# A change to a kernel

A Trainium2 kernel in Tile. Each change is traced through the code before it is run; then its result is given, and at the end why.

## The inputs

The reference program's inputs, by name, type and shape:

~~~text
x: float32 [32, 128, 512]
ctx_2048: float32 [32, 128, 512]
mask_Bx1xSxS2_ff0: float32 [32, 1, 128, 128]
L0_xattn_Wq: float32 [512, 512]
L0_xattn_bq: float32 [512]
L0_xattn_Wk: float32 [512, 128]
L0_xattn_bk: float32 [128]
L0_xattn_Wv: float32 [512, 128]
L0_xattn_bv: float32 [128]
L0_xattn_Wo: float32 [512, 512]
L0_xattn_bo: float32 [512]
L0_xattn_gamma: float32 [512]
L0_xattn_beta: float32 [512]
L1_xattn_ln1_w: float32 [512]
L1_xattn_ln1_b: float32 [512]
L1_xattn_ln2_w: float32 [512]
L1_xattn_ln2_b: float32 [512]
L1_xattn_maa_x: float32 [512]
L1_xattn_maa_w1: float32 [512, 160]
L1_xattn_maa_w2: float32 [5, 32, 512]
L1_xattn_maa_stack: float32 [5, 512]
L1_xattn_time_decay: float32 [512]
L1_xattn_decay_w1: float32 [512, 64]
L1_xattn_decay_w2: float32 [64, 512]
L1_xattn_faaaa: float32 [32, 16]
L1_xattn_Wr: float32 [512, 512]
L1_xattn_Wk: float32 [512, 512]
L1_xattn_Wv: float32 [512, 512]
L1_xattn_Wg: float32 [512, 512]
L1_xattn_Wo: float32 [512, 512]
L1_xattn_gn_w: float32 [512]
L1_xattn_gn_b: float32 [512]
L1_xattn_ffn_maa_k: float32 [512]
L1_xattn_ffn_maa_r: float32 [512]
L1_xattn_ffn_Wk: float32 [512, 512]
L1_xattn_ffn_Wr: float32 [512, 512]
L1_xattn_ffn_Wv: float32 [512, 512]
~~~

## The kernel

This version passes the check below. Parts that the changes do not touch are left out, as marked.

~~~python
from contextlib import ExitStack
from functools import partial
import concourse.bass as bass
import concourse.tile as tile
from concourse import mybir
from concourse._compat import with_exitstack
F32 = mybir.dt.float32
AF = mybir.ActivationFunctionType
ALU = mybir.AluOpType
AX = mybir.AxisListType
PSUM = bass.MemoryType.PSUM
P = 128
B = 32
T = 128
E = 512
KC = E // P
G = 2
N = G * T
NG = B // G
S = 16
HC = P // S
# ... lines 22 to 24 left out
SWITCH = 0.17
WHEN = {}
def place(name):
    parts = name.split("_")
    at = next((i for i in range(1, len(parts)) if parts[i].isdigit()), None)
    if at is None or at == len(parts) - 1 and parts[0] == "pprev":
        return 0, parts[0]
    return int(parts[at]), " ".join(parts[:at] + parts[at + 1 :])
class Cell:
    def __init__(self, tag, shape, name, t=None):
        self.tag, self.shape, self.name, self.t = tag, shape, name, t
        self.group, self.key = place(name) if tag else (0, None)
        self.uses = []
    def __call__(self):
        return self.t
class Step:
    def __init__(self, eng, work, fn, due, mode):
        self.eng, self.work, self.fn, self.due, self.mode = eng, work, fn, due, mode
        self.before, self.behind, self.fresh = set(), [], []
# ... lines 44 to 49 stand in the diff
        self.pools, self.steps, self.begun, self.turns = {}, [], {}, True
    def tag(self, name, bufs, space=None):
        kw = {} if space is None else {"space": space}
        pool = self.ctx.enter_context(self.tc.tile_pool(name=name, bufs=bufs, **kw))
        self.pools[name] = (pool, bufs, [])
    def cell(self, tag, shape, name):
        return Cell(tag, shape, name)
    def add(self, eng, work, fn, r=(), w=(), due=0.0, mode="full", of=None, move=0.0):
        s = Step(eng, work, fn, due, mode)
        names = [c if isinstance(c, tuple) else (c, "") for c in tuple(w) + tuple(r)]
        at = place(of) if of else next((c.group, f"{c.key} {p}".strip()) for c, p in names if c.key)
        s.move = move
        s.group, s.key = at[0], f"{eng} {at[1]}"
        s.due = s.group + WHEN.get(s.key, due - s.group)
        for cells, writes in ((r, False), (w, True)):
            for c in cells:
                c, part = c if isinstance(c, tuple) else (c, None)
                if writes and c.t is None and c not in s.fresh:
                    s.fresh.append(c)
                for p0, w0, s0 in c.uses:
                    if (writes or w0) and s0 is not s and s0.end is None and (p0 is None or part is None or p0 == part):
                        s.before.add(s0)
                c.uses.append((part, writes, s))
        for s0 in s.before:
            s0.behind.append(s)
        self.steps.append(s)
        return s
    def _places(self, s):
        at, gone, taken = 0.0, [], {}
# ... lines 79 to 85 stand in the diff
            pool, bufs, live = self.pools[c.tag]
            taken[c.tag] = taken.get(c.tag, 0) + 1
            if len(live) + taken[c.tag] <= bufs:
                continue
            best = None
            for o in live:
# ... lines 92 to 97 left out
            at = max(at, best[0] + 0.1)
            gone.append(best[1])
        return at, gone
    def _turns(self):
# ... lines 102 to 105 left out
        for s in self.steps:
            for c in s.fresh:
                by_tag.setdefault(c.tag, {}).setdefault(c, []).append(s.due)
        self.begun = {tag: 0 for tag in by_tag}
        for cells in by_tag.values():
            for i, c in enumerate(sorted(cells, key=lambda c: min(cells[c]))):
                c.turn = i
    def give_out(self):
        self.turns and self._turns()
# ... lines 115 to 117 left out
        for s in self.steps:
            if not s.before:
                ready[s.eng].append(s)
        todo, mode, wire = len(self.steps), "full", 0.0
        line, first = sorted([s for s in self.steps if s.eng != "SP"], key=lambda s: s.due), 0
        while todo:
# ... lines 124 to 126 left out
            for e, ss in ready.items():
                pick = None
                for s in ss:
                    if s.eng != "SP" and s.due > line[first].due + self.AHEAD:
                        continue
                    at = free[e]
                    for s0 in s.before:
                        at = max(at, s0.end + (0.0 if s0.eng == e else self.AFTER[s0.eng]))
# ... lines 135 to 137 left out
                    at = max(at, room)
# ... lines 139 to 145 left out
            _, at, s = best
            turn = SWITCH if s.eng == "PE" and s.mode != mode else 0.0
            if s.eng == "PE":
                mode = s.mode
            for c in self._places(s)[1]:
                self.pools[c.tag][2].remove(c)
            for c in s.fresh:
                if c.t is None:
                    pool, bufs, live = self.pools[c.tag]
# ... lines 155 to 171 left out
def mm(n, times=1, share=1):
    return times * max(0.00084 * n, 0.1) * 2 / share
def dve(n, per=1.06):
    return 0.14 + per * n / 1000
def act(n):
    return 0.19 + 0.8 * n / 1000
def pool_(n):
    return 0.08 + 2.3 * n / 1000
def flat(t):
    return t.rearrange("p b t -> p (b t)")
def whole(t):
    return t.rearrange("p c b t -> p (c b t)")
def mat(t):
    return t.rearrange("p d h -> p (d h)")
@with_exitstack
def xattn_rwkv_kernel(
# ... lines 188 to 200 left out
    rows: bass.AP,
    cols: bass.AP,
# ... lines 203 to 214 left out
    consts: bass.AP,
    evens: bass.AP,
    out: bass.AP,
):
    nc = tc.nc
    cp = ctx.enter_context(tc.tile_pool(name="cp", bufs=1))
    dram = ctx.enter_context(tc.tile_pool(name="dram", bufs=1, space=bass.MemoryType.DRAM))
    ident = cp.tile([P, P], F32, name="ident")
    col = cp.tile([P, NV, KC], F32, name="col")
    eps = cp.tile([P, 1], F32, name="eps")
    power = cp.tile([P, 1], F32, name="power")
    prevT = cp.tile([P, KC, B, 2], F32, name="prevT")
    nc.sync.dma_start(ident, consts[:, 35, :])
    nc.sync.dma_start(col, cols)
    nc.vector.memset(eps, 1e-5)
    nc.gpsimd.memset(power, -0.5)
    def load_w(w, width, name, pool, eng):
        t = pool.tile([P, KC, width], F32, name=name)
        eng.dma_start(t, w.rearrange("(c p) m -> p c m", p=P))
# ... lines 234 to 240 stand in the diff
        def stats():
            nc.vector.bn_stats(st(), x())
            nc.vector.bn_aggr(mv(), st())
            nc.vector.tensor_scalar_mul(mv()[:, 0:1], mv()[:, 0:1], -1.0)
        def root():
            nc.gpsimd.tensor_scalar_add(sd()[:, 0:1], mv()[:, 1:2], epsv)
            nc.gpsimd.tensor_tensor(sd()[:, 0:1], sd()[:, 0:1], power, ALU.pow)
# ... lines 248 to 285 stand in the diff
        wa = sa.enter_context(tc.tile_pool(name="wa", bufs=1))
        wt = sa.enter_context(tc.tile_pool(name="wt", bufs=3))
        pl = Plan(sa, tc)
# ... lines 289 to 295 stand in the diff
        pl.tag("sc", 1, PSUM)
        pl.tag("po", 1, PSUM)
        pl.tag("g", 3, PSUM)
        wq = load_w(Wq, E, "wq", wa, nc.scalar)
        wk = load_w(Wk, P, "wk", wa, nc.sync)
        wv = load_w(Wv, P, "wv", wa, nc.sync)
        wo = load_w(Wo0, E, "wo", wa, nc.scalar)
        bk_sb = wa.tile([P, 1], F32, name="bk_sb")
        nc.sync.dma_start(bk_sb, bk)
        ev = wa.tile([P, 2], F32, name="ev")
        nc.sync.dma_start(ev, evens)
        bv_bc = wa.tile([P, P], F32, name="bv_bc")
        nc.sync.dma_start(bv_bc, bv.broadcast_to([P, P]))
        row_bc = wa.tile([P, 3, E], F32, name="row_bc")
        for i in range(3):
            nc.sync.dma_start(row_bc[:, i, :], rows[i : i + 1, :].broadcast_to([P, E]))
        prev_sb = wa.tile([2 * B, E], F32, name="prev_sb")
# ... lines 313 to 330 stand in the diff
                "PE",
                0.1,
                lambda c=c, pt=pt: nc.tensor.transpose(
                    pt()[:, : 2 * B], prev_sb[:, c * P : (c + 1) * P], ident[: 2 * B, : 2 * B]
                ),
                w=[pt],
                due=1.5,
            )
            pl.add(
                "DVE",
                0.2,
                lambda c=c, pt=pt: nc.vector.tensor_copy(prevT[:, c].rearrange("p b r -> p (b r)"), pt()[:, : 2 * B]),
                r=[pt],
                due=1.5,
            )
        def attend(gr):
# ... lines 347 to 351 left out
            for b in range(G):
                bb = gr * G + b
                add("SP", 0.7, lambda b=b, bb=bb: nc.sync.dma_start(xs[b](), x[bb]), w=[xs[b]], due=D - 1.0, move=1.5)
                add(
                    "SP",
# ... lines 357 to 359 left out
                    move=2.0,
                    due=D - 1.0,
                )
                add("SP", 0.7, lambda b=b, bb=bb: nc.sync.dma_start(ms[b](), mask[bb]), w=[ms[b]], due=D - 0.9, move=0.5)
            xT = pl.cell("xT", [P, KC, G, T], f"xT_{gr}")
            for b in range(G):
                pt = pl.cell("g", [P, KC, T], f"pxT_{gr}_{b}")
                def turn(b=b, pt=pt):
# ... lines 368 to 450 left out
            for b in range(G):
                po = pl.cell("po", [P, 4, T], f"po_{gr}_{b}")
                sm = pl.cell("sm", [T, 32], f"sm_{gr}_{b}")
                for gp in range(2):
# ... lines 455 to 457 left out
                    def scores(b=b, gp=gp, sc=sc):
                        for g in range(2):
                            for j in range(4):
                                at = slice(32 * j, 32 * j + 32)
                                nc.tensor.matmul(
                                    sc()[:, j, g].rearrange("p e s -> p (e s)"),
                                    qT()[at, 2 * gp + g, b, :],
                                    kT()[at, b].rearrange("p e s -> p (e s)"),
# ... lines 466 to 468 left out
                    add("PE", mm(N, 8, 4), scores, r=[(qT, 2 * gp), (qT, 2 * gp + 1), kT], w=[sc], due=due, mode="rows")
                    pTs = []
                    for jp in range(2):
                        pr = pl.cell("pr", [T, 8, T], f"pr_{n}_{jp}")
                        mx = pl.cell("mx", [T, 8], f"mx_{n}_{jp}")
                        add(
                            "DVE",
                            dve(1024),
                            lambda b=b, sc=sc, jp=jp, pr=pr: nc.vector.tensor_tensor(
                                pr(),
                                sc()[:, 2 * jp : 2 * jp + 2].rearrange("p j g e s -> p (j g e) s"),
                                ms[b]().unsqueeze(1).broadcast_to([T, 8, T]),
# ... lines 481 to 483 left out
                            w=[pr],
                            due=due,
                        )
                        add(
                            "DVE",
                            dve(1024),
                            lambda pr=pr, mx=mx: nc.vector.tensor_reduce(mx(), pr(), AX.X, ALU.max, negate=True),
                            r=[pr],
                            w=[mx],
                            due=due + 0.01,
                        )
                        for i in range(2):
                            j = 2 * jp + i
# ... lines 497 to 524 stand in the diff
                                nc.tensor.matmul(
                                    po()[32 * j : 32 * j + 32, 2 * gp : 2 * gp + 2, :],
                                    v2()[:, b, j, e].rearrange("p f d -> p (f d)"),
                                    pTs[j]()[:, :, e, :],
                                    start=(e == 0),
                                    stop=(e == 1),
                                )
                    add("PE", mm(N, 8, 4), weigh, r=[v2] + pTs, w=[(po, gp)], due=due, mode="cols")
# ... lines 533 to 569 stand in the diff
                add("SP", 0.7, lambda z=z, bb=bb: nc.sync.dma_start(x1d[bb], z()), r=[z], w=[x1c[bb]], due=due, move=1.5)
        for gr in range(NG):
            attend(gr)
        with tc.manual_schedule():
            pl.give_out()
        w1 = load_w(maa_w1, 160, "w1", cp, nc.scalar)
        w2 = cp.tile([P, E], F32, name="w2")
        nc.scalar.dma_start(w2, maa_w2[0:P, :])
        wd1 = load_w(decay_w1, 64, "wd1", cp, nc.scalar)
        wd2 = cp.tile([P, E], F32, name="wd2")
        nc.scalar.dma_start(wd2[0:64], decay_w2)
        for at in (64, 96):
            nc.scalar.dma_start(wd2[at : at + 32], maa_w2[P:160, :])
        wk1 = load_w(WkT, E, "wk1", cp, nc.scalar)
        wr1 = load_w(WrT, E, "wr1", cp, nc.scalar)
        wo1 = cp.tile([P, KC, E], F32, name="wo1")
        for d in range(S):
            nc.scalar.dma_start(
                wo1[d * HC : (d + 1) * HC], WoT.rearrange("(c h d) m -> d h c m", h=HC, d=S)[d]
            )
        wv1 = cp.tile([P, KC, E], F32, name="wv1")
        wg1 = cp.tile([P, KC, E], F32, name="wg1")
        for src, dst, n in ((WvT, wv1, "v"), (WgT, wg1, "g")):
            for half in range(2):
                tmp = wt.tile([P, 2, E], F32, tag="wtmp", name=f"wtmp_{n}{half}")
                nc.scalar.dma_start(
                    tmp, src.rearrange("(c p) m -> p c m", p=P)[:, 2 * half : 2 * half + 2, :]
                )
                for c in range(2):
                    nc.gpsimd.tensor_copy(
                        dst[:, 2 * half + c].rearrange("p (c d h) -> p c d h", d=S, h=HC),
                        tmp[:, c].rearrange("p (c h d) -> p c d h", h=HC, d=S),
                    )
        fv = load_w(fWvT, E, "fv", cp, nc.scalar)
# ... lines 604 to 606 left out
        rows3 = wa.tile([P, 3, P], F32, name="rows3")
        gcol = cp.tile([P, 2, KC], F32, name="gcol")
        for d in range(S):
            at = slice(d * HC, (d + 1) * HC)
            by_d = consts.rearrange("(h d) n m -> d h n m", d=S)[d]
            nc.scalar.dma_start(rows3[at], by_d[:, 32:35, :])
            nc.scalar.dma_start(
                gcol[at], cols.rearrange("(h d) v c -> d h v c", d=S)[d][:, GNW : GNB + 1, :]
            )
        same_t = wa.tile([P, P], F32, name="same")
        nc.scalar.dma_start(same_t, consts[:, 33, :])
        heads8 = same_t.rearrange("p (h d) -> p h d", d=S)[:, :, 0]
        give = cp.tile([P, 4, 4, HC], F32, name="give")
        nc.vector.memset(give, 0.0)
        for dd in range(4):
            nc.vector.tensor_copy(give[:, dd, dd, :], heads8)
        share = cp.tile([P, KC, S, HC], F32, name="share")
        for c in range(KC):
            nc.vector.tensor_scalar_mul(
                share[:, c], heads8.unsqueeze(1).broadcast_to([P, S, HC]), col[:, U, c : c + 1]
# ... lines 627 to 643 stand in the diff
    pl.tag("g", 3, PSUM)
    add, cell = pl.add, pl.cell
    kx, vx, vd = [], [], []
    for i in range(2):
        t = fix.tile([P, KC, G, T], F32, name=f"kx{i}")
        kx.append(Cell(None, None, f"kx{i}", t=t))
        t = fix.tile([P, KC, 1 + N], F32, name=f"vx{i}")
        nc.gpsimd.memset(t, 0.0)
        vx.append(Cell(None, None, f"vx{i}", t=t))
        vd.append([])
# ... lines 654 to 663 stand in the diff
        nc.vector.memset(t[:, 2 * i : 2 * i + 2], 0.0)
    w4 = Cell(None, None, "w4", t=t)
    def shift(zs, gr, which, wcol, bcol, row, due):
        xn = cell("xn", [P, KC, G, T + 1], f"xn{which}_{gr}")
        sx = cell("sx", [P, KC, G, T], f"sx{which}_{gr}")
        add(
            "ACT",
            0.2,
            lambda: nc.scalar.copy(xn()[:, :, :, 0], prevT[:, :, gr * G : (gr + 1) * G, row]),
            r=zs,
# ... lines 674 to 676 left out
        for c2 in range(0, KC, 2):
            pt = cell("g", [P, 2, G, T], f"pxn{which}_{gr}_{c2}")
            def turn(c2=c2, pt=pt):
                for i in range(2):
                    for b in range(G):
                        nc.tensor.transpose(pt()[:, i, b], zs[b]()[:, (c2 + i) * P : (c2 + i + 1) * P], ident)
            add("PE", 0.43, turn, r=zs, w=[pt], due=due, mode="turn")
            for i in range(2):
                c = c2 + i
                add(
                    "ACT",
                    0.56,
                    lambda c=c, i=i, pt=pt: nc.scalar.activation(
                        xn()[:, c, :, 1:], pt()[:, i], AF.Identity, bias=col[:, bcol, c : c + 1], scale=col[:, wcol, c : c + 1]
                    ),
                    r=[pt],
# ... lines 693 to 695 left out
        for c in range(0, KC, 2):
            add(
                "POOL",
# ... lines 699 to 738 left out
    def project(w, src, m0, m, name, due, to=0):
        pp = cell("g", [P, E], name)
# ... lines 741 to 748 left out
        pp = cell("g", [P, 2, N], name)
# ... lines 750 to 761 left out
    def by_token(src, b, w, name, due):
        pp = cell("g", [P, E], name)
        for c2 in range(0, KC, 2):
            def go(c2=c2):
                for c in (c2, c2 + 1):
                    nc.tensor.matmul(
                        pp(),
                        src()[:, c, b, :],
                        (w() if isinstance(w, Cell) else w)[:, c, :],
# ... lines 771 to 773 left out
            add("PE", mm(E, 2), go, r=[(src, c2), (src, c2 + 1)] + weights(w), w=[pp], due=due)
# ... lines 775 to 777 left out
    def rows_of(gr, which):
        xs = [cell("x" + which, [T, E], f"x1{which}_{gr}_{b}") for b in range(G)]
        for b in range(G):
            bb = gr * G + b
            add("SP", 0.7, lambda b=b, bb=bb: nc.sync.dma_start(xs[b](), x1d[bb]), r=[x1c[bb]], w=[xs[b]], due=gr - 2.0, move=1.5)
        return xs
    def load1(gr):
        g = Group()
        g.gr = gr
        g.xt = rows_of(gr, "t")
        g.st = cell("s0", [P, G, KC, S], f"s0_{gr}")
        for b in range(G):
            bb = gr * G + b
            add(
                "SP",
                0.7,
                lambda b=b, bb=bb: nc.sync.dma_start(
                    g.st()[:, b],
                    s0[bb].rearrange("r e -> (r e)").rearrange("(c p d) -> p c d", c=KC, d=S),
                ),
                w=[(g.st, b)],
                move=2.0,
                due=gr - 1.5,
            )
        return g
    def front(g):
        gr = g.gr
# ... lines 805 to 821 stand in the diff
        hd = cell("hd", [P, N], f"hd_{gr}")
        pp0 = project(w1, xx, 0, P, f"ph0_{gr}", D + 0.15)
        add("ACT", act(N), lambda: nc.scalar.activation(h0(), pp0()[:, :N], AF.Tanh), r=[pp0], w=[h0], due=D + 0.15)
        def x5s(ids, due):
            ts = {i: cell("x5", [P, KC, G, T], f"x5_{gr}_{i}") for i in ids}
            for c2 in range(0, KC, 2):
                if ids[0] < 4:
                    pps = {i: cell("g", [P, 2, N], f"px5_{gr}_{i}_{c2}") for i in ids}
                    at = {(i, c2 + c): (pps[i], c, 32 * i) for i in ids for c in range(2)}
                elif c2 == 0:
                    pps = {c: cell("g", [P, 2, N], f"px5_{gr}_4_{c}") for c in range(2)}
                    at = {(4, c): (pps[c % 2], c // 2, 64 + 32 * (c % 2)) for c in range(KC)}
                wi, hi = (w2, h0) if ids[0] < 4 else (wd2, hd)
                def go(at=at, wi=wi, hi=hi):
                    for (i, c), (pp, half, lo) in sorted(at.items(), key=lambda a: a[0][1]):
# ... lines 837 to 843 left out
                if ids[0] < 4 or c2 == 0:
                    add("PE", mm(N, len(at) // 2), go, r=[hi], w=list(pps.values()), due=due, mode="rows")
                for i in ids:
                    for c in range(c2, c2 + 2):
                        pp, half, _ = at[i, c]
                        add(
                            "DVE",
                            0.48,
                            lambda i=i, c=c, pp=pp, half=half: nc.vector.scalar_tensor_tensor(
                                flat(ts[i]()[:, c]),
# ... lines 854 to 857 left out
                                ALU.mult,
# ... lines 859 to 863 left out
                    add(
                        "POOL",
                        pool_(512),
                        lambda i=i, c2=c2: nc.gpsimd.tensor_add(
                            ts[i]()[:, c2 : c2 + 2].rearrange("p c b t -> p (c b) t"),
                            ts[i]()[:, c2 : c2 + 2].rearrange("p c b t -> p (c b) t"),
                            xn()[:, c2 : c2 + 2, :, 1:].rearrange("p c b t -> p (c b) t"),
                        ),
                        r=[(xn, c2), (xn, c2 + 1)],
                        w=[(ts[i], c2), (ts[i], c2 + 1)],
# ... lines 874 to 876 left out
        def heads(src, w, dst, off, tag, due):
            for c in range(0, KC, 2):
                pp = project2(w, src, c, f"p{tag}_{gr}_{c}", due)
                add(
                    "ACT",
                    act(512),
                    lambda c=c, pp=pp: nc.scalar.copy(
                        (dst()[:, c : c + 2, off:] if off else dst()[:, c : c + 2].rearrange("p c b t -> p c (b t)")), pp()
                    ),
                    r=[pp],
                    w=[(dst, c), (dst, c + 1)],
                    due=due,
                )
        xw, xk = x5s((1, 0), D + 0.25)
# ... lines 891 to 907 stand in the diff
        heads(xv, wv1, g.v, 1, "v", D + 0.6)
        g.vd = vd[gr % 2]
        for c in range(KC):
            def store(c=c):
                for j in range(4):
# ... lines 913 to 915 left out
            add("SP", 2.6, store, r=[(g.v, c)], w=[g.vd[c]], of=f"vd_{gr}_{c}", due=D + 0.6, move=1.0)
        g.r = cell("r", [P, KC, G, T], f"r_{gr}")
        g.rk = [cell("rk", [P, 2, G, T], f"rk_{gr}_{i}") for i in range(2)]
        for c in range(0, KC, 2):
            pp = project2(wr1, xr, c, f"pr_{gr}_{c}", D + 0.7)
            add(
                "ACT",
                act(512),
                lambda c=c, pp=pp: nc.scalar.copy(whole(g.r()[:, c : c + 2]), pp().rearrange("p c n -> p (c n)")),
# ... lines 925 to 928 left out
            add(
                "DVE",
                dve(512),
                lambda c=c, pp=pp: nc.vector.tensor_tensor(
# ... lines 933 to 935 left out
                    ALU.mult,
# ... lines 937 to 942 left out
        g.gt = cell("gt", [P, KC, G, T], f"gt_{gr}")
        for c in range(0, KC, 2):
            pp = project2(wg1, xg, c, f"pg_{gr}_{c}", D + 0.85)
            both = [(g.gt, c), (g.gt, c + 1)]
            add(
                "ACT",
                act(512),
                lambda c=c, pp=pp: nc.scalar.activation(
                    whole(g.gt()[:, c : c + 2]), pp().rearrange("p c n -> p (c n)"), AF.Tanh, scale=0.5
                ),
                r=[pp],
                w=both,
                due=D + 0.85,
            )
            def gates(c=c, pp=pp):
                gc = whole(g.gt()[:, c : c + 2])
                nc.vector.scalar_tensor_tensor(gc, gc, 1.0, pp().rearrange("p c n -> p (c n)"), ALU.add, ALU.mult)
            add("DVE", dve(512), gates, r=[pp], w=both, due=D + 0.85)
        g.ew = cell("ew", [P, KC, G, T], f"ew_{gr}")
        for c2 in range(0, KC, 2):
            pp = cell("g", [P, 2, N], f"pew_{gr}_{c2}")
            def decays(c2=c2, pp=pp):
                for i in range(2):
                    nc.tensor.matmul(
                        pp()[:, i], wd2[0:64, (c2 + i) * P : (c2 + i + 1) * P], hd()[0:64], start=True, stop=True
                    )
            add("PE", mm(N, 2), decays, r=[hd], w=[pp], due=D + 0.95, mode="rows")
            for i in range(2):
                c = c2 + i
                add(
                    "ACT",
                    0.48,
                    lambda c=c, i=i, pp=pp: nc.scalar.activation(
                        flat(g.ew()[:, c]), pp()[:, i], AF.Exp, bias=col[:, TD, c : c + 1]
                    ),
                    r=[pp],
                    w=[(g.ew, c)],
                    due=D + 0.95,
                )
# ... lines 982 to 988 stand in the diff
            k, v, r = g.k, g.v, g.r
            add(
                "ACT",
                act(1016),
                lambda c=c: nc.scalar.activation(
                    w4()[:, :, :, 1:T],
                    g.ew()[:, c, :, 0 : T - 1].unsqueeze(1).broadcast_to([P, 4, G, T - 1]),
# ... lines 996 to 1000 left out
                of=f"w4_{n}",
# ... lines 1002 to 1005 left out
            add(
                "PE",
                mm(N),
                lambda c=c, pd=pd: nc.tensor.matmul(pd()[:, :N], mat(share[:, c]), flat(g.rk[c // 2]()[:, c % 2]), start=True, stop=True),
# ... lines 1010 to 1013 left out
            add(
                "DVE",
                dve(N),
                lambda c=c, own=own, pd=pd: nc.vector.tensor_tensor(
                    own(), pd()[:, :N].rearrange("p (b t) -> p b t", b=G), v()[:, c, 1:].rearrange("p (b t) -> p b t", b=G), ALU.mult
# ... lines 1019 to 1025 left out
            for dd in range(4):
                due = D + 0.06 * dd
                q, e = dd // 2, dd % 2
                if e == 0:
                    kv = cell("kv", [P, 2, 4, G, T], f"kv_{n}_{q}")
# ... lines 1031 to 1064 left out
                ar = cell("ar", [P, 4, N], f"ar_{n}_{dd}")
                tiles.append(ar)
                add(
                    "DVE",
                    2.3,
                    lambda kv=kv, a=a, e=e: nc.vector.tensor_tensor_scan(
                        a().rearrange("p j b t -> p (j b t)"),
                        w4().rearrange("p j b t -> p (j b t)"),
                        kv()[:, e].rearrange("p j b t -> p (j b t)"),
                        0.0,
                        ALU.mult,
                        ALU.add,
                    ),
                    r=[(kv, e), w4],
# ... lines 1079 to 1081 left out
                add(
                    "DVE",
                    dve(1024),
                    lambda c=c, a=a, ar=ar: nc.vector.tensor_tensor(
                        ar(),
                        a().rearrange("p j b t -> p j (b t)"),
                        flat(r()[:, c]).unsqueeze(1).broadcast_to([P, 4, N]),
                        ALU.mult,
                    ),
                    r=[a, (r, c)],
                    w=[ar],
# ... lines 1093 to 1096 left out
                def read_out(d0=dd - 1, tiles=tiles, acc=acc):
                    for d in (d0, d0 + 1):
                        for j in range(4):
                            nc.tensor.matmul(
                                acc()[32 * j : 32 * j + 32, :N],
                                give[:, d].rearrange("p e h -> p (e h)"),
                                tiles[d]()[:, j],
                                start=(d == 0),
# ... lines 1105 to 1111 stand in the diff
                dve(N),
                lambda acc=acc, own=own: nc.vector.tensor_add(flat(own()), acc()[:, :N], flat(own())),
                r=[acc],
                w=[own],
                of=f"raw_{n}",
                due=due,
            )
            add(
                "PE",
                mm(N),
                lambda pc=pc, own=own: nc.tensor.matmul(pc()[:, :N], mat(centre), flat(own()), start=True, stop=True),
                r=[own],
                w=[pc],
                due=due,
            )
            add(
                "ACT",
                act(N),
                lambda c=c, pc=pc: nc.scalar.activation(
                    flat(g.att()[:, c]), pc()[:, :N], AF.Copy, scale=gcol[:, 0, c : c + 1]
                ),
                r=[pc],
# ... lines 1134 to 1140 stand in the diff
        g.rstd = cell("rstd", [P, N], f"rstd_{gr}")
# ... lines 1142 to 1192 stand in the diff
        g.x1 = rows_of(gr, "c")
# ... lines 1194 to 1211 stand in the diff
        kk = cell("x5", [P, KC, G, T], f"kk_{gr}")
        fk, fr = [cell("wf", [P, KC, E], f"{n}_{gr}") for n in ("fk", "fr")]
        for f, src in ((fk, fWkT), (fr, fWrT)):
            add(
                "SP",
                0.7,
                lambda f=f, src=src: nc.sync.dma_start(f(), src.rearrange("(c p) m -> p c m", p=P)),
                w=[f],
                move=6.0,
                due=D + 0.5,
            )
        for c in range(0, KC, 2):
            pp = project2(fk, xk, c, f"pkk_{gr}_{c}", D + 0.5)
            both = [(kk, c), (kk, c + 1)]
            add(
                "ACT",
                act(512),
                lambda c=c, pp=pp: nc.scalar.activation(
                    whole(kk()[:, c : c + 2]), pp().rearrange("p c n -> p (c n)"), AF.Relu
                ),
                r=[pp],
                w=both,
                due=D + 0.5,
            )
            add(
                "ACT",
                act(512),
                lambda c=c: nc.scalar.activation(whole(kk()[:, c : c + 2]), whole(kk()[:, c : c + 2]), AF.Square),
                w=both,
                due=D + 0.5,
            )
        for b in range(G):
# ... lines 1244 to 1246 left out
            pr = by_token(xr, b, fr, f"prr_{gr}_{b}", due)
# ... lines 1248 to 1257 left out
            add("POOL", pool_(512), lambda b=b, rr=rr: nc.gpsimd.tensor_add(rr(), rr(), g.x1[b]()), r=[g.x1[b]], w=[rr], due=due)
# ... lines 1259 to 1261 left out
    for gr in range(NG):
# ... lines 1263 to 1268 left out
def _constants(np):
    head = np.kron(np.eye(P // S), np.ones((S, S)))
    at = np.arange(P) % S
# ... lines 1272 to 1281 left out
def kernel(**inputs):
# ... lines 1283 to 1294 left out
    consts, evens = _constants(np)
# ... lines 1296 to 1326 left out
    for name, a in arrays.items():
        a = np.ascontiguousarray(a)
        sent[f"in_{name}_dram"] = a
        args.append(
            nc.dram_tensor(f"in_{name}_dram", a.shape, mybir.dt.from_np(a.dtype), kind="ExternalInput").ap()
        )
    args.append(nc.dram_tensor("out_0_dram", (B, T, E), F32, kind="ExternalOutput").ap())
# ... lines 1334 to 1337 left out
~~~

## The check

Each version is built for the chip and then run in the instruction-level simulator with its race detector on. The run must end, and the outputs must be finite and agree with the reference within bounds. A version can fail by a data race, a semaphore race, a deadlock, NaN or inf, wrong values, a read of memory that it has not written, or a refusal by the build. The simulator fills memory that was never written with NaN and refuses most reads of bytes that still belong to an earlier tile. Tile gives a tile its slot at its first write; tiles of one tag take their slots in the order in which the code first writes them, while other ready work may be reordered; a deadlock over slots is found when the kernel is built.

## Change 1, to the kernel above

~~~diff
--- before.py
+++ after.py
@@ -44,6 +44,7 @@
         self.end = None
 class Plan:
     AHEAD = 0.6
+    FREE = ("g",)
     AFTER = {"PE": 0.25, "DVE": 0.1, "ACT": 0.15, "POOL": 0.12, "SP": 0.0}
     def __init__(self, ctx, tc):
         self.ctx, self.tc = ctx, tc
@@ -79,7 +80,7 @@
         fresh = [c for c in s.fresh if c.t is None]
         for c in fresh:
             taken[c.tag] = taken.get(c.tag, 0) + 1
-        if self.turns and any(c.turn - self.begun[c.tag] >= taken[c.tag] for c in fresh):
+        if self.turns and any(c.tag not in self.FREE and c.turn - self.begun[c.tag] >= taken[c.tag] for c in fresh):
             return None, gone
         taken = {}
         for c in fresh:
@@ -234,7 +235,7 @@
         return t
     x1d = [dram.tile([T, E], F32, name=f"x1d_{b}") for b in range(B)]
     x1c = [Cell(None, None, f"x1d_{b}", t=x1d[b]) for b in range(B)]
-    def norm(pl, x, z, name, epsv, due):
+    def norm(pl, x, z, name, epsv, due, pool=False):
         st = pl.cell("ln_st", [P, nc.vector.BN_STATS_DIM], f"st_{name}")
         mv = pl.cell("ln_mv", [P, nc.vector.BN_AGGR_DIM], f"mv_{name}")
         sd = pl.cell("ln_sd", [P, 2], f"sd_{name}")
@@ -248,38 +249,22 @@
             nc.gpsimd.tensor_tensor(sd()[:, 1:2], mv()[:, 0:1], sd()[:, 0:1], ALU.mult)
         pl.add("DVE", dve(512) + 0.35, stats, r=[x], w=[st, mv], due=due)
         pl.add("POOL", 1.0, root, r=[mv], w=[sd], due=due)
-        pl.add(
-            "POOL",
-            pool_(512),
-            lambda: nc.gpsimd.tensor_scalar(z(), x(), sd()[:, 0:1], sd()[:, 1:2], ALU.mult, ALU.add),
-            r=[x, sd],
-            w=[z],
-            due=due,
-        )
-    def sum_norm(pl, x, z, sm, name, epsv, due):
-        mv = pl.cell("ln_mv", [P, 2], f"mv_{name}")
-        sd = pl.cell("ln_sd", [P, 2], f"sd_{name}")
-        pl.add("POOL", 0.25, lambda: nc.gpsimd.tensor_scalar_mul(mv()[:, 0:1], sm(), -1.0 / E), r=[sm], w=[(mv, 0)], due=due)
+        if pool:
+            pl.add(
+                "POOL",
+                pool_(512),
+                lambda: nc.gpsimd.tensor_scalar(z(), x(), sd()[:, 0:1], sd()[:, 1:2], ALU.mult, ALU.add),
+                r=[x, sd],
+                w=[z],
+                due=due,
+            )
+            return
         pl.add(
             "ACT",
-            0.8,
-            lambda: nc.scalar.activation(z(), x(), AF.Square, bias=mv()[:, 0:1], accum_out=mv()[:, 1:2]),
-            r=[x, (mv, 0)],
-            w=[z, (mv, 1)],
-            due=due,
-        )
-        def root():
-            nc.gpsimd.tensor_scalar(sd()[:, 0:1], mv()[:, 1:2], 1.0 / E, epsv, ALU.mult, ALU.add)
-            nc.gpsimd.tensor_tensor(sd()[:, 0:1], sd()[:, 0:1], power, ALU.pow)
-            nc.gpsimd.tensor_tensor(sd()[:, 1:2], mv()[:, 0:1], sd()[:, 0:1], ALU.mult)
-        pl.add("POOL", 1.0, root, r=[(mv, 0), (mv, 1)], w=[sd], due=due)
-        pl.add(
-            "ACT",
-            0.82,
+            act(512),
             lambda: nc.scalar.activation(z(), x(), AF.Identity, bias=sd()[:, 1:2], scale=sd()[:, 0:1]),
             r=[x, sd],
             w=[z],
-            of=f"zz_{name}",
             due=due,
         )
     with ExitStack() as sa:
@@ -289,7 +274,7 @@
         pl.turns = False
         for tag, bufs in (("x", 6), ("z", 2), ("ct", 2), ("m", 4), ("xT", 2), ("qT", 2), ("kT", 2), ("pr", 3)):
             pl.tag(tag, bufs)
-        for tag, bufs in (("pT", 4), ("oT", 2), ("bc", 2), ("mx", 6), ("sm", 2), ("rs", 2), ("rT", 2)):
+        for tag, bufs in (("pT", 4), ("oT", 3), ("bc", 2), ("mx", 6), ("sm", 2), ("rs", 2), ("rT", 2)):
             pl.tag(tag, bufs)
         for tag in ("ln_st", "ln_mv", "ln_sd"):
             pl.tag(tag, 2)
@@ -313,18 +298,15 @@
         nc.sync.dma_start(prev_sb, prev)
         bq4 = wa.tile([P, KC], F32, name="bq4")
         nc.vector.tensor_scalar_mul(bq4, col[:, BQ], 0.25)
-        sel = wa.tile([32, 4, P], F32, name="sel")
-        nc.vector.memset(sel, 0.0)
-        firsts = consts.rearrange("(k d) n m -> d k n m", d=S)[0]
-        for g in range(4):
-            for j in range(4):
-                at = 8 * j + 2 * g
-                nc.scalar.dma_start(sel[at : at + 2, g, :], firsts[2 * j : 2 * j + 2, 33, :])
         v2s = []
         for i in range(2):
             t = wa.tile([T, G, 4, 2, 2, S], F32, name=f"v2_{i}")
             nc.gpsimd.memset(t, 0.0)
             v2s.append(Cell(None, None, f"v2_{i}", t=t))
+        rds = []
+        for i in range(4):
+            t = dram.tile([4, 8, T], F32, name=f"rd_{i}")
+            rds.append(Cell(None, None, f"rd_{i}", t=t))
         for c in range(KC):
             pt = pl.cell("g", [P, E], f"pprev_{c}")
             pl.add(
@@ -497,28 +479,25 @@
                             pT = pl.cell("pT", [T, 2, 2, T], f"pT_{n}_{j}")
                             pt = pl.cell("g", [T, 4, T], f"ppT_{n}_{j}")
                             pTs.append(pT)
-                            def exps(i=i, pr=pr, mx=mx, h0=8 * j + 4 * gp, sm=sm):
+                            def exps(i=i, pr=pr, mx=mx, h0=16 * gp + 2 * j, sm=sm):
                                 for h in range(4):
                                     nc.scalar.activation(
                                         pr()[:, 4 * i + h, :],
                                         pr()[:, 4 * i + h, :],
                                         AF.Exp,
                                         bias=mx()[:, 4 * i + h : 4 * i + h + 1],
-                                        accum_out=sm()[:, h0 + h : h0 + h + 1],
+                                        accum_out=sm()[:, h0 + 8 * (h // 2) + h % 2 :][:, 0:1],
                                     )
-                            add("ACT", 2.3, exps, r=[mx], w=[(pr, i), (sm, 2 * j + gp)], due=due)
+                            add("ACT", 1.75, exps, r=[mx], w=[(pr, i), (sm, 2 * j + gp)], due=due)
                             def turn(i=i, pr=pr, pt=pt):
                                 for h in range(4):
                                     nc.tensor.transpose(pt()[:, h, :], pr()[:, 4 * i + h, :], ident)
                             add("PE", 0.43, turn, r=[(pr, i)], w=[pt], due=due, mode="turn")
-                            add(
-                                "DVE",
-                                dve(512),
-                                lambda pt=pt, pT=pT: nc.vector.tensor_copy(pT().rearrange("p g e t -> p (g e) t"), pt()),
-                                r=[pt],
-                                w=[pT],
-                                due=due,
-                            )
+                            dst = lambda pT=pT: pT().rearrange("p g e t -> p (g e) t")
+                            if j == 0:
+                                add("ACT", act(512), lambda pt=pt, dst=dst: nc.scalar.copy(dst(), pt()), r=[pt], w=[pT], due=due)
+                            else:
+                                add("DVE", dve(512), lambda pt=pt, dst=dst: nc.vector.tensor_copy(dst(), pt()), r=[pt], w=[pT], due=due)
                     def weigh(b=b, gp=gp, pTs=pTs, po=po):
                         for e in range(2):
                             for j in range(4):
@@ -533,37 +512,32 @@
                 due = D + 0.5 * b + 0.45
                 n = f"{gr}_{b}"
                 rs = pl.cell("rs", [T, 32], f"rs_{n}")
-                rT = pl.cell("rT", [32, T], f"rT_{n}")
-                pt = pl.cell("g", [P, E], f"prT_{n}")
-                pb = pl.cell("g", [P, 4, T], f"pb_{n}")
+                rT = pl.cell("rT", [T, 32], f"rT_{n}")
                 bc = pl.cell("bc", [P, 4, T], f"bc_{n}")
                 oT = pl.cell("oT", [P, 4, T], f"oT_{n}")
                 pw = pl.cell("g", [P, E], f"pw_{n}")
                 xb = xs[b]
                 z = pl.cell("z", [T, E], f"z_{n}")
                 add("DVE", 0.3, lambda rs=rs, sm=sm: nc.vector.reciprocal(rs(), sm()), r=[sm], w=[rs], due=due)
-                add("PE", 0.2, lambda pt=pt, rs=rs: nc.tensor.transpose(pt()[:32, :T], rs(), ident), r=[rs], w=[pt], due=due, mode="turn")
-                add("DVE", dve(T), lambda pt=pt, rT=rT: nc.vector.tensor_copy(rT(), pt()[:32, :T]), r=[pt], w=[rT], due=due)
-                def broad(pb=pb, rT=rT):
-                    for g in range(4):
-                        nc.tensor.matmul(pb()[:, g], sel[:, g, :], rT(), start=True, stop=True)
-                add("PE", mm(T, 4), broad, r=[rT], w=[pb], due=due)
-                add("ACT", act(512), lambda pb=pb, bc=bc: nc.scalar.copy(bc(), pb()), r=[pb], w=[bc], due=due)
-                add(
-                    "DVE",
-                    dve(512),
-                    lambda oT=oT, po=po, bc=bc: nc.vector.tensor_tensor(oT(), po(), bc(), ALU.mult),
-                    r=[po, bc],
-                    w=[oT],
-                    due=due,
-                )
+                add("DVE", 0.25, lambda rT=rT, rs=rs: nc.vector.transpose(rT(), rs()), r=[rs], w=[rT], due=due)
+                rd = rds[2 * (gr % 2) + b]
+                def away(rd=rd, rT=rT):
+                    for i in range(4):
+                        nc.sync.dma_start(rd()[:, :, 32 * i : 32 * i + 32].rearrange("g k q -> (g k) q"), rT()[32 * i : 32 * i + 32])
+                add("SP", 1.8, away, r=[rT], w=[rd], of=f"rd_{n}", due=due, move=0.3)
+                def spread(rd=rd, bc=bc):
+                    for k in range(8):
+                        nc.sync.dma_start(bc()[S * k : S * k + S], rd()[:, k].unsqueeze(0).broadcast_to([S, 4, T]))
+                add("SP", 3.6, spread, r=[rd], w=[bc], due=due, move=1.5)
+                add("ACT", act(512), lambda oT=oT, po=po: nc.scalar.copy(oT(), po()), r=[po], w=[oT], due=due)
+                add("POOL", pool_(512), lambda oT=oT, bc=bc: nc.gpsimd.tensor_mul(oT(), oT(), bc()), r=[bc], w=[oT], due=due)
                 for g2 in range(0, 4, 2):
                     def proj(g2=g2, pw=pw, oT=oT):
                         for g in (g2, g2 + 1):
                             nc.tensor.matmul(pw(), oT()[:, g, :], wo[:, g, :], start=(g == 0), stop=(g == 3))
                     add("PE", mm(E, 2), proj, r=[oT], w=[pw], due=due)
                 add("DVE", dve(512), lambda pw=pw, xb=xb: nc.vector.tensor_add(xb(), pw(), xb()), r=[pw], w=[xb], due=due)
-                norm(pl, xb, z, f"a_{n}", 1e-6, due)
+                norm(pl, xb, z, f"a_{n}", 1e-6, due, pool=True)
                 add("POOL", pool_(512), lambda z=z: nc.gpsimd.tensor_mul(z(), z(), row_bc[:, 1, :]), w=[z], due=due)
                 add("POOL", pool_(512), lambda z=z: nc.gpsimd.tensor_add(z(), z(), row_bc[:, 2, :]), w=[z], due=due)
                 bb = gr * G + b
@@ -627,17 +601,24 @@
             )
         centre = cp.tile([P, S, HC], F32, name="centre")
         nc.vector.tensor_copy(centre, rows3[:, 0].rearrange("p (h d) -> p d h", d=S))
-        mean = cp.tile([P, 4, HC], F32, name="mean")
-        nc.vector.tensor_copy(
-            mean, rows3[:, 2].rearrange("p (h d) -> p h d", d=S)[:, :, 0].unsqueeze(1).broadcast_to([P, 4, HC])
-        )
+        mean = cp.tile([P, 32], F32, name="mean")
+        nc.vector.memset(mean, 0.0)
+        nc.vector.tensor_copy(mean[:, 0:HC], rows3[:, 2].rearrange("p (h d) -> p h d", d=S)[:, :, 0])
+        back_n = wa.tile([P, P], F32, name="back_n")
+        nc.vector.memset(back_n, 0.0)
+        for c in range(KC):
+            nc.scalar.dma_start(
+                back_n[32 * c : 32 * c + HC], consts.rearrange("(h d) n m -> d h n m", d=S)[0][:, 33, :]
+            )
+        back = cp.tile([P, S, HC], F32, name="back")
+        nc.vector.tensor_copy(back, back_n.rearrange("p (h d) -> p d h", d=S))
     pl = Plan(ctx, tc)
     fix = ctx.enter_context(tc.tile_pool(name="fix", bufs=1))
     for tag, bufs in (("xt", 2), ("xc", 2), ("s0", 3), ("z", 3), ("xn", 2), ("sx", 2), ("x5", 4), ("h0", 1), ("hd", 1)):
         pl.tag(tag, bufs)
     for tag, bufs in (("ew", 1), ("r", 2), ("gt", 2), ("att", 1), ("rstd", 1), ("rk", 3), ("own", 2)):
         pl.tag(tag, bufs)
-    for tag, bufs in (("sq", 1), ("wf", 1), ("kv", 3), ("ar", 3), ("ln_sm", 3), ("ln_mv", 3), ("ln_sd", 3)):
+    for tag, bufs in (("sq", 4), ("wf", 1), ("kv", 3), ("ar", 3), ("ln_st", 2), ("ln_mv", 2), ("ln_sd", 2)):
         pl.tag(tag, bufs)
     pl.tag("a", 1, PSUM)
     pl.tag("acc", 1, PSUM)
@@ -654,10 +635,6 @@
         for c in range(KC):
             t = dram.tile([HC, 4, 4, N], F32, name=f"vd{i}_{c}")
             vd[i].append(Cell(None, None, f"vd{i}_{c}", t=t))
-    rds = []
-    for i in range(2):
-        t = dram.tile([KC, 32, N], F32, name=f"rd1_{i}")
-        rds.append(Cell(None, None, f"rd1_{i}", t=t))
     wp = ctx.enter_context(tc.tile_pool(name="wp", bufs=1, space=PSUM))
     t = wp.tile([P, 4, G, T], F32, name="w4")
     for i in range(2):
@@ -805,17 +782,7 @@
         D = gr - 1.0
         zs = [cell("z", [T, E], f"zt_{gr}_{b}") for b in range(G)]
         for b in range(G):
-            sm = cell("ln_sm", [P, 1], f"smt_{gr}_{b}")
-            add(
-                "ACT",
-                0.8,
-                lambda b=b, sm=sm: nc.scalar.activation(zs[b](), g.xt[b](), AF.Copy, accum_out=sm()),
-                r=[g.xt[b]],
-                w=[zs[b], sm],
-                of=f"smt_{gr}_{b}",
-                due=D,
-            )
-            sum_norm(pl, g.xt[b], zs[b], sm, f"t_{gr}_{b}", 1e-5, D)
+            norm(pl, g.xt[b], zs[b], f"t_{gr}_{b}", 1e-5, D)
         xn, sx = shift(zs, gr, "t", LN1W, LN1B, 1, D + 0.05)
         xx = mixed(xn, sx, MAAX, "x5", f"xx_{gr}", D + 0.1)
         h0 = cell("h0", [P, N], f"h0_{gr}")
@@ -891,17 +858,20 @@
         pdd = cell("g", [P, E], f"pdd_{gr}")
         def hidden():
             for c in range(KC):
-                for i, w, src in (
-                    (0, wd1[:, c, 0:32], xw),
-                    (1, wd1[:, c, 32:64], xw),
-                    (2, w1[:, c, P:160], xx),
-                    (3, w1[:, c, P:160], xx),
-                ):
+                for i, w, src in ((0, wd1[:, c, 0:32], xw), (1, wd1[:, c, 32:64], xw), (2, w1[:, c, P:160], xx)):
                     nc.tensor.matmul(
                         pdd()[32 * i : 32 * i + 32, :N], w, flat(src()[:, c]), start=(c == 0), stop=(c == KC - 1)
                     )
         add("PE", mm(N, 4), hidden, r=[xw, xx], w=[pdd], due=D + 0.35, mode="cols")
-        add("ACT", act(N), lambda: nc.scalar.activation(hd(), pdd()[:, :N], AF.Tanh), r=[pdd], w=[hd], due=D + 0.35)
+        for at, of in ((slice(0, 96), slice(0, 96)), (slice(96, P), slice(64, 96))):
+            add(
+                "ACT",
+                act(N),
+                lambda at=at, of=of: nc.scalar.activation(hd()[at], pdd()[of, :N], AF.Tanh),
+                r=[pdd],
+                w=[(hd, at.start)],
+                due=D + 0.35,
+            )
         g.k, g.v = kx[gr % 2], vx[gr % 2]
         heads(xk, wk1, g.k, 0, "k", D + 0.4)
         xv, xr = x5s((2, 3), D + 0.5)
@@ -982,7 +952,7 @@
     def recurrence(g):
         gr = g.gr
         g.att = cell("att", [P, KC, G, T], f"att_{gr}")
-        g.sq = cell("sq", [P, KC, N], f"sq_{gr}")
+        g.sq = []
         for c in range(KC):
             D = gr + 0.25 * c
             n = f"{gr}_{c}"
@@ -1105,7 +1075,9 @@
                                 stop=(d == 3),
                             )
                 add("PE", mm(N, 8, 4), read_out, r=tiles[dd - 1 :], w=[acc], due=due, mode="cols")
+            sq = cell("sq", [P, N], f"sq_{n}")
             pc = cell("g", [P, E], f"pc_{n}")
+            g.sq.append(sq)
             due = D + 0.25
             add(
                 "DVE",
@@ -1134,7 +1106,7 @@
                 w=[(g.att, c)],
                 due=due,
             )
-            add("ACT", act(N), lambda c=c, pc=pc: nc.scalar.activation(g.sq()[:, c], pc()[:, :N], AF.Square), r=[pc], w=[(g.sq, c)], due=due)
+            add("ACT", act(N), lambda sq=sq, pc=pc: nc.scalar.activation(sq(), pc()[:, :N], AF.Square), r=[pc], w=[sq], due=due)
     def tail(g):
         gr = g.gr
         D = gr + 1.0
@@ -1142,51 +1114,36 @@
         pvar = cell("g", [P, E], f"pvar_{gr}")
         def variances():
             for c in range(KC):
-                nc.tensor.matmul(pvar()[32 * c : 32 * c + 32, :N], mat(mean), g.sq()[:, c], start=True, stop=True)
-        add("PE", mm(N, 2), variances, r=[g.sq], w=[pvar], due=D, mode="cols")
+                nc.tensor.matmul(pvar()[32 * c : 32 * c + 32, :N], mean, g.sq[c](), start=True, stop=True)
+        add("PE", mm(N, 2), variances, r=g.sq, w=[pvar], due=D, mode="cols")
         add(
             "ACT", 3.0, lambda: nc.scalar.activation(g.rstd(), pvar()[:, :N], AF.Sqrt, bias=eps), r=[pvar], w=[g.rstd], due=D
         )
         add("DVE", 1.7, lambda: nc.vector.reciprocal(g.rstd(), g.rstd()), w=[g.rstd], due=D)
-        bc = cell("sq", [P, KC, N], f"bc_{gr}")
-        rd = rds[gr % 2]
-        add("SP", 0.7, lambda: nc.sync.dma_start(rd().rearrange("c r n -> (c r) n"), g.rstd()), r=[g.rstd], w=[rd], of=f"rd_{gr}", due=D, move=0.7)
-        def spread():
-            for i in range(4):
-                nc.sync.dma_start(bc()[32 * i : 32 * i + 32], rd().rearrange("c r n -> r c n"))
-        add("SP", 1.8, spread, r=[rd], w=[bc], due=D + 0.02, move=3.0)
-        for c in range(0, KC, 2):
-            both = [(g.att, c), (g.att, c + 1)]
-            add(
-                "POOL",
-                pool_(512),
-                lambda c=c: nc.gpsimd.tensor_mul(
-                    whole(g.att()[:, c : c + 2]), whole(g.att()[:, c : c + 2]), bc()[:, c : c + 2].rearrange("p c n -> p (c n)")
+        pbs = [cell("g", [P, 2, N], f"pb_{gr}_{i}") for i in range(2)]
+        def broad():
+            for c in range(KC):
+                at = slice(32 * c, 32 * c + 32)
+                nc.tensor.matmul(pbs[c % 2]()[:, c // 2], mat(back)[at], g.rstd()[at], start=True, stop=True)
+        add("PE", mm(N, 1, 0.8), broad, r=[g.rstd], w=pbs, due=D + 0.05, mode="rows")
+        for c in range(KC):
+            add(
+                "DVE",
+                dve(N),
+                lambda c=c: nc.vector.tensor_mul(pbs[c % 2]()[:, c // 2], pbs[c % 2]()[:, c // 2], flat(g.att()[:, c])),
+                r=[(g.att, c)],
+                w=[(pbs[c % 2], c // 2)],
+                of=f"pb_{gr}_{c}",
+                due=D + 0.05,
+            )
+            add(
+                "DVE",
+                0.48,
+                lambda c=c: nc.vector.scalar_tensor_tensor(
+                    flat(g.gt()[:, c]), pbs[c % 2]()[:, c // 2], gcol[:, 1, c : c + 1], flat(g.gt()[:, c]), ALU.add, ALU.mult
                 ),
-                r=[bc],
-                w=both,
-                of=f"gm_{gr}_{c}",
-                due=D + 0.05,
-            )
-            for i in range(2):
-                add(
-                    "ACT",
-                    0.48,
-                    lambda c=c + i: nc.scalar.activation(
-                        flat(g.att()[:, c]), flat(g.att()[:, c]), AF.Identity, bias=gcol[:, 1, c : c + 1]
-                    ),
-                    w=[both[i]],
-                    of=f"ga_{gr}_{c + i}",
-                    due=D + 0.05,
-                )
-            add(
-                "POOL",
-                pool_(512),
-                lambda c=c: nc.gpsimd.tensor_mul(
-                    whole(g.gt()[:, c : c + 2]), whole(g.gt()[:, c : c + 2]), whole(g.att()[:, c : c + 2])
-                ),
-                r=both,
-                w=[(g.gt, c), (g.gt, c + 1)],
+                r=[(pbs[c % 2], c // 2)],
+                w=[(g.gt, c)],
                 of=f"gn_{gr}_{c}",
                 due=D + 0.05,
             )
@@ -1194,18 +1151,15 @@
         zs = [cell("z", [T, E], f"zc_{gr}_{b}") for b in range(G)]
         for b in range(G):
             pp = by_token(g.gt, b, wo1, f"pwo_{gr}_{b}", D + 0.15 + 0.05 * b)
-            sm = cell("ln_sm", [P, 1], f"smc_{gr}_{b}")
             add(
                 "DVE",
                 dve(512),
-                lambda b=b, pp=pp, sm=sm: nc.vector.scalar_tensor_tensor(
-                    g.x1[b](), pp(), 1.0, g.x1[b](), ALU.mult, ALU.add, accum_out=sm()
-                ),
+                lambda b=b, pp=pp: nc.vector.tensor_add(g.x1[b](), pp(), g.x1[b]()),
                 r=[pp],
-                w=[g.x1[b], sm],
+                w=[g.x1[b]],
                 due=D + 0.2 + 0.05 * b,
             )
-            sum_norm(pl, g.x1[b], zs[b], sm, f"c_{gr}_{b}", 1e-5, D + 0.2 + 0.05 * b)
+            norm(pl, g.x1[b], zs[b], f"c_{gr}_{b}", 1e-5, D + 0.2 + 0.05 * b)
         xn, sx = shift(zs, gr, "c", LN2W, LN2B, 0, D + 0.35)
         xk = mixed(xn, sx, FMK, "x5", f"yk_{gr}", D + 0.4)
         xr = mixed(xn, sx, FMR, "x5", f"yr_{gr}", D + 0.45)
~~~

### Trace

1. Hunks in order.
- `FREE = ("g",)`: `_places` skips the turn test for tag `g` (PSUM, 3 slots).
- `norm` gains `pool=`; its ACT form is the default. `sum_norm` is gone.
- `oT` goes from 2 to 3 slots.
- `sel` is removed; four DRAM cells `rds`, each [4,8,T], are added.
- `exps` changes its `sm` columns. The `pT` copy is on ACT for j=0.
- The softmax reciprocal goes through `nc.vector.transpose`, DRAM `rd`, then `bc`. `oT` is an ACT copy followed by a POOL multiply.
- `mean` becomes [P,32], zero beyond column 8. `back_n` and `back` are new.
- Tags: `sq` 4, `ln_st`/`ln_mv`/`ln_sd` 2 each, `ln_sm` gone. The second plan's `rds` is gone.
- `front` uses `norm`; `hidden` drops its fourth matmul; `hd` is written in two parts.
- `g.sq` is a list of [P,N] cells. `tail` broadcasts `rstd` by matmul into `pbs`, with DVE work on them.
- The `tail` residual is a plain add followed by `norm`.

2. `FREE`. Question: can unordered `g` cells leave three slots held by half-built sums? `by_token` holds one `pp` over two steps, so two of them may wait for later chunks of `gt`. Those chunks come from `pbs`, which are already placed before any `gt` chunk is normalised, so they need no further slot. Plan 1 already runs with `pl.turns = False` on a 3-slot `g`. For the `shift`/`mixed`/`project` chain the picking lines are left out. No cycle is shown, and a small doubt stays.

3. `norm` on ACT. `stats` writes `st`, `mv`; `root` writes `sd[:,0:1]` = (var+eps)^-0.5 and `sd[:,1:2]` = -mean·rstd; ACT computes `scale*x + bias`. The Trainium skill's ScalarE page gives `func(scale * in + bias)`, so z is right. `ln_st`, `ln_mv` and `ln_sd` all exist in plan 2, and neither remaining printed caller uses `ln_sm`. Closed.

4. Softmax columns. With h = 2g+e, the column is 16gp+2j+8(h//2)+h%2, that is 8(2gp+g)+(2j+e). First: gp=0, j=0, h=0 gives 0. Middle: gp=0, j=2, h=3 gives 4+8+1=13. Last: gp=1, j=3, h=3 gives 16+6+8+1=31. All 32 columns are written once. The `sm` parts `2*j+gp` run 0..7 and the reciprocal reads the whole cell. Closed.

5. DVE transpose. `rs` and `rT` are both [128,32]: four 32×32 blocks, each transposed within its own partitions, so `rT[32i+a, q] = rs[32i+q, a]`. `away` sends rows 32i.. to `rd()[:, :, 32i:32i+32]`; `(g k)` merges strides 1024 and 128 into one of 128, shape [32,32]. So `rd[g,k,t]` holds head a=8g+k at token t. `spread` puts `rd[:,k]` on partitions 16k..16k+15. `po` has partition 32j+16e+d = 16(2j+e)+d and free index 2gp+g. The k and g agree. Closed.

6. Order through `rd`. Index `2*(gr%2)+b` gives 0..3; group gr+2 rewrites the same cell. `w=[rd]` and `r=[rd]` order the planner, and the tile comes from the `dram` pool, so Tile tracks its accesses as it does for `x1d`. `bc` is filled by k=0..7, all 128 partitions, before the POOL multiply with `r=[bc]`. That POOL operation touches only SBUF (`oT`, `bc`); ACT does the PSUM read. Closed.

7. `pT` on ACT: [T,4,T] to the same merged shape, with `dst` bound by default argument. Closed.

8. `mean` and `back`. `variances` writes `pvar[32c:32c+32]`: rows 0..7 carry variances, rows 8..31 zero. Sqrt with `eps` then reciprocal gives about 316 there, finite. `back_n` is zeroed, then rows 32c..32c+7 receive head indicators, so zero times 316 adds nothing. `back` is reordered `p d h`, as `centre` is. The memset and the DMAs overlap, and Tile orders them. SBUF: `sel` frees 2 KiB against 2 KiB for the third `oT`; `sq` is 4×1 KiB against 4 KiB; `back` adds 512 B. No meaningful growth.

9. `hd`. The first part copies 0:96 to 0:96; the second copies `pdd[64:96]` to `hd[96:128]`, replacing the duplicated matmul of the same `w1`, `xx`. Both source quadrants are written by `hidden`. Closed.

10. `broad`, by hand. Each `pbs` cell is [P,2,N] fp32 = 2·256·4 = 2048 B, one whole bank.
- c=0: rows 0:32, output `pbs[0][:,0]`.
- c=1: rows 32:64, output `pbs[1][:,0]`.
- c=2: rows 64:96, output `pbs[0][:,1]`.
- c=3: rows 96:128, output `pbs[1][:,1]`.
So c=0 and c=2 write one bank from row tiles 0 and 64, and c=1 and c=3 write one bank from row tiles 32 and 96. All four outputs cover all 128 partitions, so every quadrant is shared.

11. Question: does something order c=0 before c=2? The four matmuls are issued back to back in one step, all `start=True`, on one engine. The Trainium skill's TensorE page says that matmuls in distinct row groups run concurrently, with starts about 4 ns apart; a 256-column stream lasts far longer. Its PSUM page says that different row tiles cannot access one bank at the same time, that software must synchronise them, and that disjoint columns do not help. Tile gives two TensorE instructions queue order only, which is not enough across row tiles. No printed line puts a wait between c=0 and c=2.

12. Does the kernel elsewhere share a bank this way? In `x5s` the id-4 case uses `pps[c % 2]` with row `64 + 32 * (c % 2)`: c=0 and c=2 share both bank and row tile 64, c=1 and c=3 share row tile 96. The other ids use `pps[i]` with `32 * i`, and `scores` uses `sc()[:, j, g]` with rows 32j. Each bank there has one row tile, so the new pairing is different in kind. The suspicion stands.

13. Remaining `tail` work. `tensor_mul` has one PSUM input and one SBUF input and a 4-byte output; `scalar_tensor_tensor` computes (pb+bias)·gt from one PSUM input. Both are legal, and the `(pbs, half)` parts follow `broad`. `sq` takes 4 cells per group, freed by `variances`. Closed.

14. Weighing. The arithmetic and ownership of the rewritten paths hold. The certain fault lies in `broad`: on every trip of `tail`, two pairs of unordered row-tile matmuls hit one PSUM bank. A slot deadlock from `FREE` is only possible. The forecast is a data race in the form of a PSUM bank conflict; the residual doubt is whether the detector counts two TensorE writes in disjoint columns.

Verdict before the run: it fails with a data race (chance of passing: 21 in 100).

### Result

The version failed with a data race.

~~~text
PsumBankConflict: PSUM bank conflict (core 0): PE WRITE(pb_0_0_8294) and the earlier PE WRITE(pb_0_0_8294) both use PSUM bank 4, partitions 0-31, and nothing orders them: the earlier instruction is PE instruction #3080 and engine PE is only synchronized with PE instructions through #3071. PSUM collision: two Tensor Engine matmuls from different row tiles (stationary operands at SBUF partitions 0 and 64, tiling mode 32x128) write the same PSUM bank quadrant (partitions 0-127 and 0-127) without ordering. The PE array runs different row tiles of one tiling mode concurrently; on trn2 this is NRT error 1004 (PSUM_COLLISION) at 4 or more fp32 columns per matmul and silently wrong sums at 1-2 columns.
Prior Instruction I-8296 :  PE Matmult wait:S[DVE_49]>=871 out=[dt.float32@pb_0_0_8294_set:[[512, 128], [1, 256]]] in=[dt.float32@rstd_0_8240_set:[[256, 32], [1, 256]], dt.float32@back_7212_set:[[128, 32], [1, 128]]] start_tensor_calc=True stop_tensor_calc=True tile_size=(32, 128) tile_position=(0, 0) 
Current Instruction I-8298 :  PE Matmult out=[dt.float32@pb_0_0_8294_set+256:[[512, 128], [1, 256]]] in=[dt.float32@rstd_0_8240_set+16384:[[256, 32], [1, 256]], dt.float32@back_7212_set+8192:[[128, 32], [1, 128]]] start_tensor_calc=True stop_tensor_calc=True tile_size=(32, 128) tile_position=(64, 0)  update:S[PE_49]+=11
~~~

## Trying a fix

Steps 10 and 11 found this fault: I-8296 and I-8298 are c=0 and c=2 of `broad`, in bank 4 of `pb_0_0`, row tiles 0 and 64. A repair must give each row tile its own bank; three `g` slots forbid four live cells, hence one step per c.

~~~diff
--- before.py
+++ after.py
@@ -1121,17 +1121,16 @@
         )
         add("DVE", 1.7, lambda: nc.vector.reciprocal(g.rstd(), g.rstd()), w=[g.rstd], due=D)
-        pbs = [cell("g", [P, 2, N], f"pb_{gr}_{i}") for i in range(2)]
-        def broad():
-            for c in range(KC):
+        for c in range(KC):
+            pb = cell("g", [P, E], f"pb_{gr}_{c}")
+            def broad(c=c, pb=pb):
                 at = slice(32 * c, 32 * c + 32)
-                nc.tensor.matmul(pbs[c % 2]()[:, c // 2], mat(back)[at], g.rstd()[at], start=True, stop=True)
-        add("PE", mm(N, 1, 0.8), broad, r=[g.rstd], w=pbs, due=D + 0.05, mode="rows")
-        for c in range(KC):
+                nc.tensor.matmul(pb()[:, :N], mat(back)[at], g.rstd()[at], start=True, stop=True)
+            add("PE", mm(N), broad, r=[g.rstd], w=[pb], due=D + 0.05, mode="rows")
             add(
                 "DVE",
                 dve(N),
-                lambda c=c: nc.vector.tensor_mul(pbs[c % 2]()[:, c // 2], pbs[c % 2]()[:, c // 2], flat(g.att()[:, c])),
+                lambda c=c, pb=pb: nc.vector.tensor_mul(pb()[:, :N], pb()[:, :N], flat(g.att()[:, c])),
                 r=[(g.att, c)],
-                w=[(pbs[c % 2], c // 2)],
+                w=[pb],
                 of=f"pb_{gr}_{c}",
                 due=D + 0.05,
@@ -1140,8 +1139,8 @@
                 "DVE",
                 0.48,
-                lambda c=c: nc.vector.scalar_tensor_tensor(
-                    flat(g.gt()[:, c]), pbs[c % 2]()[:, c // 2], gcol[:, 1, c : c + 1], flat(g.gt()[:, c]), ALU.add, ALU.mult
+                lambda c=c, pb=pb: nc.vector.scalar_tensor_tensor(
+                    flat(g.gt()[:, c]), pb()[:, :N], gcol[:, 1, c : c + 1], flat(g.gt()[:, c]), ALU.add, ALU.mult
                 ),
-                r=[(pbs[c % 2], c // 2)],
+                r=[pb],
                 w=[(g.gt, c)],
                 of=f"gn_{gr}_{c}",
~~~

Each cell now fills one bank and takes one matmul, so no bank sees two row tiles within a cell. A slot is reused only after the DVE reads of the earlier cell, which waited for its matmul. Tile counts grow from two `g` cells to four per group, but each needs one slot and no later one, so no hold-and-wait arises among these four cells. SBUF is unchanged. The remaining risks are the unordered `g` cells in `by_token` and a fault this one hid. Chance of passing: 84 in 100.

The patched version passed the check.

The run confirms separate banks per row tile; the patched version was not run on a chip. It cures the fault, and the DRAM detour stays out of the tail. It gives up four matmuls in one step: c=3 likely needs a slot that an earlier cell frees. "hence one step per c" overstates the limit: `pl.tag("g", 3, PSUM)` would also hold two cells per step. "A repair must give each row tile its own bank" is too strong as well: a real wait between the two matmuls that share a bank would also do. No other printed place pairs row tiles in a bank.

## Why change 1 failed

The deciding rule is in the Trainium skill's PSUM page: different row tiles may not access one bank at the same time, and software must synchronise them. Before the change, `rstd` was spread through DRAM by `nc.sync.dma_start`, with no row-tiled matmul in `tail`. A chip would be harmed: the message gives error 1004 at 4 or more columns, and each matmul here writes 256. The fixed form on a chip: not run.

The trace in hindsight. The forecast was right. Step 10 paired the banks with the row tiles, and step 11 decided it with the row-tile rule. The result settles the doubt closing step 14: the checker does count two TensorE writes in disjoint columns. Step 2's deadlock doubt over `FREE` is settled for the build, since the failing version was built and ran as far as the conflict, and the patched version, which passed, leaves that line alone. Step 2's remark that the `pbs` cells are all placed beforehand no longer holds there: each cell now takes its slot in its own step. Step 2 left the picking lines unread.

To carry over. When matmuls with K of 64 or less read operands at different start partitions, list (row tile, bank) for each. Two row tiles of one tiling mode that write the same PSUM bank quadrant need a wait or an explicit drain between them, or separate banks, even with disjoint columns and one issuing engine.
